# A change to a kernel

A Trainium2 kernel in raw Bass. Each change is traced through the code before it is run; then its result is given, and at the end why.

## The inputs

The reference program's inputs, by name, type and shape:

~~~text
L0_attn_a_x: float32 [4, 512, 128]
L0_attn_a_W: float32 [400, 128]
L0_attn_b_Wi: float32 [128, 128]
L0_attn_b_Wf: float32 [128, 128]
L0_attn_b_Wg: float32 [128, 128]
L0_attn_b_conv_i: float32 [128, 4]
L0_attn_b_conv_f: float32 [128, 4]
L0_attn_b_g_norm_weight: float32 [128]
L0_attn_b_Wo: float32 [128, 128]
L0_ffn_gate_w: float32 [8, 128]
L0_ffn_expert_bias: float32 [8]
L0_ffn_w1: float32 [8, 128, 352]
L0_ffn_w2: float32 [8, 352, 128]
L0_ffn_w3: float32 [8, 128, 352]
~~~

## The kernel

This version passes the check below. Parts that the changes do not touch are left out, as marked.

~~~python
from contextlib import ExitStack
import concourse.bass as bass
from concourse import mybir
F32 = mybir.dt.float32
BF16 = mybir.dt.bfloat16
I32 = mybir.dt.int32
U32 = mybir.dt.uint32
ALU = mybir.AluOpType
ACT = mybir.ActivationFunctionType
AX = mybir.AxisListType
ADD, SUB, MUL = ALU.add, ALU.subtract, ALU.mult
P = 128
B, T, C = 4, 512, 128
NT = B * T // P
TB = T // P
H, HS = 16, 8
VW = HS + 1
GH = 4
NG = H // GH
GROUPS = B * NG
NE, HID = 8, 352
HC = [(0, 128), (128, 128), (256, 96)]
HP = P * len(HC)
TOPK = 2
HT = NT // 2
JOBS = 23
ALL = 4 * JOBS
ROWS, OUTS = 12, 8
LN_EPS = 1e-5
LOG_EPS = 1e-7
CONV_K = 4
NEG = -1e30
OFF = [(i, j) for i in range(1, TB) for j in range(i)]
PAIR = {ij: n for n, ij in enumerate(OFF + [(j, j) for j in range(TB)])}
NOFF = len(OFF)
UNITS = 10
# ... lines 37 to 53 stand in the diff
    xs_d = [nc.dram_tensor(f"scaled_rows{m}", [HT * TOPK * P, C], F32, kind="Internal").ap() for m in range(4)]
    parts_d = nc.dram_tensor("parts", [2, 2, H, 5, HS, T], BF16, kind="Internal").ap()
    gates_d = nc.dram_tensor("gates", [B, 2, 3, H, T], BF16, kind="Internal").ap()
    yr_d = [nc.dram_tensor(f"token_out{m}", [(HT * TOPK + JOBS) * P, C], F32, kind="Internal").ap() for m in range(4)]
    with ExitStack() as ctx:
        def sb(name, shape, dt=F32):
            return ctx.enter_context(nc.sbuf_tensor(name, shape, dt))
        def sem(name):
            return ctx.enter_context(nc.semaphore(name))
        ps = ctx.enter_context(nc.psum_tensor("ps", [P, 8, 512], F32))
        ident = sb("ident", [P, P])
        identb = sb("identb", [P, P], BF16)
        tri = sb("tri", [P, P])
# ... lines 67 to 73 stand in the diff
        carry1 = sb("carry1", [P, NE, HT])
        zeros = sb("zeros", [P, C])
        mhalf = sb("mhalf", [P, HT])
        iolane = sb("iolane", [P, P])
        idhi = sb("idhi", [P, 1])
        idlo = sb("idlo", [P, TOPK, HT])
        idpad = sb("idpad", [P, JOBS])
        ebt = sb("ebt", [P, NE])
        WT = sb("WT", [P, 3 * C + H])
        gwT = sb("gwT", [P, NE])
        xt = sb("xt", [P, NT, C])
        xh = sb("xh", [P, NT, C])
        xT = sb("xT", [P, NT * P])
        xs = xT[:, :].rearrange("p (i k c) -> p i k c", i=HT, k=TOPK)
        st6 = sb("st6", [P, NT, 6])
        mv = sb("mv", [P, NT, 2])
        lnv = sb("lnv", [P, NT])
        lnr = sb("lnr", [P, NT])
        mneg = sb("mneg", [P, NT])
        shift = sb("shift", [P, NT])
        s_const = sem("s_const")
        s_x = sem("s_x")
        s_w = sem("s_w")
        s_eb = sem("s_eb")
        s_dve = sem("s_dve")
# ... lines 99 to 108 left out
        own = {"dve": (nc.vector, s_dve), "act": (nc.scalar, s_act), "pool": (nc.gpsimd, s_pool)}
        def link(ins, who="dve"):
            count[who] += 1
            engine, done = own[who]
            ins.then_inc(done, 1)
            engine.wait_ge(done, count[who])
# ... lines 115 to 117 left out
        def norm_number(n, b):
            return b if n == 0 else B + NORMS.index((n, b))
        def batch(b):
            return slice(TB * b, TB * b + TB)
        def norm_stats_half(hf):
            v = nc.vector
            t = slice(HT * hf, HT * hf + HT)
# ... lines 125 to 131 left out
        def norm_root_half(hf):
            g = nc.gpsimd
            t = slice(HT * hf, HT * hf + HT)
# ... lines 135 to 165 left out
        def norm_root(n, b):
            g = nc.gpsimd
            g.wait_ge(s_var, 2 + NORMS.index((n, b)) + 1)
            ins = g.tensor_tensor(lnr[:, batch(b)], lnv[:, batch(b)], mhalf[:, 0:TB], ALU.pow)
            if by_scalar(n, b):
                link(ins, who="pool")
                ins = g.tensor_tensor(shift[:, batch(b)], mneg[:, batch(b)], lnr[:, batch(b)], MUL)
            ins.then_inc(s_std, 1)
        def norm_apply(n, b):
            v = nc.vector
            v.wait_ge(s_xTp, norm_number(n - 1, b) + 1)
            v.wait_ge(s_std, 2 + NORMS.index((n, b)) + 1)
            for i in range(TB * b, TB * b + TB):
                v.tensor_scalar(xh[:, i, :], xt[:, i, :], mv[:, i, 0:1], lnr[:, i:i + 1], SUB, MUL).then_inc(s_norm, 1)
        def norm_scalar(b, k):
            a = nc.scalar
            a.wait_ge(s_xTp, norm_number(0, b) + 1)
            a.wait_ge(s_std, 2 + NORMS.index((1, b)) + 1)
            for i in range(TB * b + 2 * k, TB * b + 2 * k + 2):
                a.activation(xh[:, i, :], xt[:, i, :], ACT.Identity, bias=shift[:, i:i + 1], scale=lnr[:, i:i + 1]).then_inc(s_nact, 1)
        def turn_tensor(n, b, bank):
# ... lines 187 to 191 left out
            for k in range(TB):
                ins = pe.transpose(ps[:, bank, P * k:P * k + P], xh[:, TB * b + k, :], ident[:, :])
            ins.then_inc(s_xTp, 1)
        def turn_scalar(n, b, bank):
# ... lines 196 to 200 left out
            a.activation(xT[:, 512 * b:512 * b + 512], ps[:, bank, :], ACT.Copy).then_inc(s_xT, 1)
# ... lines 202 to 213 left out
        base = sb("base", [P, HT, NE])
        tiles = sb("tiles", [P, NE])
        ends = sb("ends", [P, NE])
        first = sb("first", [P, NE])
# ... lines 218 to 221 left out
        sloti = sb("sloti", [P, TOPK, HT], I32)
        jobi = sb("jobi", [P, TOPK, HT], I32)
# ... lines 224 to 228 left out
        padf = sb("padf", [P, JOBS])
        idh = sb("idh", [P, JOBS])
        id_in = sb("id_in", [P, 2, JOBS], U32)
        id_out = sb("id_out", [P, 2, JOBS], U32)
        jobf = sb("jobf", [P, JOBS])
        job_expert = sb("job_expert", [P, 2, JOBS], I32)
        room = sb("room", [P, (2 * B + B) * T])
        qk = room[:, 0:2 * B * T].rearrange("p (n b t) -> p n b t", n=2, b=B)
        gk = room[0:3 * H, 2 * B * T:3 * B * T].bitcast(BF16).rearrange("r (b n t) -> r b n t", b=B, n=2)
        w13 = room[:, 0:NE * 2 * HID].rearrange("p (e m h) -> p e m h", e=NE, m=2)
        room2 = sb("room2", [P, 2 * 3 * T])
        part = room2[:, :].bitcast(BF16).rearrange("p (a n k t) -> p a n k t", a=2, n=2, k=3)
        rest = sb("rest", [P, 2, T])
        inlane = rest[:, :, :].rearrange("p n t -> p (n t)").bitcast(BF16).rearrange("p (r l) -> p r l", r=TOPK * HT)
        tiled = sb("tiled", [P, ROWS * C])
        rows = tiled[:, :].rearrange("p (n c) -> p n c", n=ROWS)
        def gate_keys(G, r):
            own, n = slice(96, 102), T // 2
            free = xh[own, (2 + G % 2) * TB:(3 + G % 2) * TB, :].rearrange("p i c -> p (i c)")
            other = (WT[own, 0:n], keys[own, :]) if G % 2 else (tiled[own, 8 * C:8 * C + n], tiled[own, 8 * C + n:12 * C])
            return (free[:, 0:n], free[:, n:2 * n], *other)[r].bitcast(BF16)
        w2s = room2[:, 0:NE * len(HC) * C].rearrange("p (e k c) -> p e k c", e=NE, k=len(HC))
        att = ctx.enter_context(ExitStack())
        def asb(name, shape, dt=F32):
            return att.enter_context(nc.sbuf_tensor(name, shape, dt))
# ... lines 254 to 260 stand in the diff
        feps = asb("feps", [P, B])
        va = asb("va", [P, NT, H, VW])
        z = asb("z", [P, NT, H])
        az = asb("az", [P, NT, H])
        lg = asb("lg", [P, NT, H])
        Gt = asb("Gt", [P, B, TB, H])
        Ct = asb("Ct", [P, B, TB, H])
        dec = asb("dec", [P, B, NOFF, H])
        rowf = asb("rowf", [P, B, TB, H])
        vp = asb("vp", [P, 2, NOFF, H, VW])
        A = asb("A", [P, 3, 1024])
# ... lines 272 to 278 stand in the diff
        YS = asb("YS", [P, TB, H, VW])
        rn = asb("rn", [P, TB, H])
        s_wT = sem("s_wT")
        s_wTc = sem("s_wTc")
        s_qkp = sem("s_qkp")
        s_qk = sem("s_qk")
        s_vzp = sem("s_vzp")
        s_vz = sem("s_vz")
        s_l = sem("s_l")
        s_lg = sem("s_lg")
        s_gp = sem("s_gp")
        s_gt = sem("s_gt")
        s_dif = sem("s_dif")
        s_exp = sem("s_exp")
        s_gTp = sem("s_gTp")
        s_gT = sem("s_gT")
        s_g3 = sem("s_g3")
        s_mx = sem("s_mx")
        s_mxa = sem("s_mxa")
        s_fs = sem("s_fs")
        s_part = sem("s_part")
        s_gpart = sem("s_gpart")
        s_vp = sem("s_vp")
        s_store = sem("s_store")
        s_stack = [sem("s_stack0"), sem("s_stack1")]
        s_fill = sem("s_fill")
        s_keys = [sem("s_keys0"), sem("s_keys1")]
        s_zb = sem("s_zb")
        s_S = sem("s_S")
        s_A = sem("s_A")
        s_Q = sem("s_Q")
        s_D = sem("s_D")
# ... lines 311 to 323 stand in the diff
        def proj_sync():
            sp = nc.sync
            for b in range(B):
                sp.dma_start(xt[:, TB * b:TB * b + TB, :], x_rows[:, TB * b:TB * b + TB, :]).then_inc(s_x, 16)
            sp.dma_start(Wrows[:, :, :], W[0:3 * C, :].rearrange("(n p) c -> p n c", p=P)).then_inc(s_w, 16)
            sp.dma_start(Wgr[:, :], W[3 * C:3 * C + H, :]).then_inc(s_w, 16)
            sp.dma_start(gwr[:, :], gate_w).then_inc(s_w, 16)
            sp.dma_start(ebt[:, :], ebias.partition_broadcast(P)).then_inc(s_eb, 16)
        def fill_sync():
            sp = nc.sync
            sp.wait_ge(s_const, 4)
            for t in (QS, KS):
                rows96 = t[72:96].rearrange("p s h t -> p (s h t)").bitcast(F32).rearrange("p (n c) -> p n c", c=C)
                sp.dma_start(rows96, bc(zeros[0:24, :].unsqueeze(1), [24, rows96.shape[1], C])).then_inc(s_fill, 16)
            wide = KS[96:102].rearrange("p s h t -> p (s h t)").bitcast(F32).rearrange("p (n c) -> p n c", c=C)
            sp.dma_start(wide, bc(zeros[0:6, :].unsqueeze(1), [6, wide.shape[1], C])).then_inc(s_fill, 16)
            gates = QS[96:102].rearrange("p s h (n c) -> p (s h n) c", c=P)
            sp.dma_start(gates, bc(onesb[0:6, :].unsqueeze(1), [6, gates.shape[1], P])).then_inc(s_fill, 16)
        def keys_sync(G):
            sp, b = nc.sync, G // NG
            if G < 2:
                sp.wait_ge(s_vzp, 3 + G)
                for r in range(GH):
                    gates = gate_keys(G, r)[0:3].rearrange("p (n c) -> p n c", c=P)
                    sp.dma_start(gates, bc(onesb[0:3, :].unsqueeze(1), [3, gates.shape[1], P])).then_inc(s_keys[G], 16)
            else:
                sp.wait_ge(s_D, GH * (G - 1))
            for r in range(GH):
                sp.dma_start(gate_keys(G, r)[3:6], gates_d[b, 1, :, GH * (G % NG) + r, :]).then_inc(s_keys[G % 2], 16)
        def stack_sync(n):
            sp, b, half, slot = nc.sync, n // 2, n % 2, n % 2
            if half == 0:
                sp.wait_ge(s_part, PARTS * (b + 1))
                if b >= 2:
                    sp.wait_ge(s_stack[0], STACKS * (b - 1))
                    sp.wait_ge(s_stack[1], STACKS * (b - 1))
                for which, pieces in ((0, 3), (1, 5)):
                    for k in range(pieces):
                        sp.dma_start(parts_d[b % 2, which, :, k, :, :], part[:, b % 2, which, k % 3, :]).then_inc(s_store, 16)
                sp.wait_ge(s_gpart, b + 1)
                sp.dma_start(gates_d[b].rearrange("n k h t -> (k h) n t"), gk[:, b]).then_inc(s_store, 16)
                sp.wait_ge(s_store, STORES * (b + 1))
            if n >= 2:
                sp.wait_ge(s_S, PAIRS * 2 * (n - 1))
                sp.wait_ge(s_D, 8 * (n - 1))
            heads = slice(8 * half, 8 * half + 8)
            for k in range(3):
                sp.dma_start(QS[24 * k:24 * k + 24, slot, :, :],
                             parts_d[b % 2, 0, heads, 0:3, :, :].rearrange("h k d t -> (k d) h t")).then_inc(s_stack[slot], 16)
                sp.dma_start(KS[24 * k:24 * k + 24, slot, :, :],
                             parts_d[b % 2, 1, heads, k:k + 3, :, :].rearrange("h k d t -> (k d) h t")).then_inc(s_stack[slot], 16)
# ... lines 375 to 380 stand in the diff
                link(g.memset(t[:], v), who="pool")
            def triangle(t, op, fill, base, pattern, cm):
                g.affine_select(out=t[:], in_=t[:], compare_op=op, fill=fill, base=base,
                                pattern=pattern, channel_multiplier=cm).then_inc(s_const, 1)
            part1(ident, 0.0)
            triangle(ident, ALU.not_equal, 1.0, 0, [[-1, P]], 1)
            part1(tri, 1.0)
            triangle(tri, ALU.is_ge, 0.0, 0, [[1, P]], -1)
            g.memset(zeros[:, :], 0.0).then_inc(s_const, 1)
            g.memset(onesb[:, :], 1.0).then_inc(s_const, 1)
            g.memset(ones[:, :], 1.0).then_inc(s_const, 1)
            g.memset(va[:, :, :, HS:VW], 1.0).then_inc(s_const, 1)
            link(g.memset(mhalf[:, :], -0.5), who="pool")
            norm_root_half(0)
# ... lines 395 to 401 stand in the diff
            triangle(trib, ALU.is_ge, 0.0, -1, [[1, P]], -1)
            g.iota(iom8[:, :], [[1, NE]], base=-8, channel_multiplier=0, allow_small_or_imprecise_dtypes=True).then_inc(s_const, 1)
            g.iota(iojob[:, :], [[1, JOBS]], base=0, channel_multiplier=0, allow_small_or_imprecise_dtypes=True).then_inc(s_const, 1)
            g.iota(io128[:, :], [[P, HT]], base=0, channel_multiplier=0, allow_small_or_imprecise_dtypes=True).then_inc(s_const, 1)
            g.iota(iolane[:, :], [[1, P]], base=0, channel_multiplier=0, allow_small_or_imprecise_dtypes=True).then_inc(s_const, 1)
            g.iota(idhi[:, :], [[1, 1]], base=HT * TOPK, channel_multiplier=HT * TOPK, allow_small_or_imprecise_dtypes=True).then_inc(s_const, 1)
            g.iota(idpad[:, :], [[P, JOBS]], base=HT * TOPK * (P + 1), channel_multiplier=1, allow_small_or_imprecise_dtypes=True).then_inc(s_const, 1)
            g.iota(idlo[:, :, :], [[1, TOPK], [TOPK, HT]], base=0, channel_multiplier=0, allow_small_or_imprecise_dtypes=True).then_inc(s_const, 1)
            part1(carry1, 1.0)
            g.memset(carry1[:, :, 0:1], 0.0).then_inc(s_const, 1)
            bound_pool(1)
            for n in range(NOFF):
                decayed_pool(0, n)
        def bound_pool(hf):
            g = nc.gpsimd
            g.wait_ge(s_mx, 4 * (hf + 1))
            b2 = slice(2 * hf, 2 * hf + 2)
            g.partition_all_reduce(mxa[:, b2, :].rearrange("p b n -> p (b n)"), mx[:, b2, :].rearrange("p b n -> p (b n)"),
                                   P, bass.bass_isa.ReduceOp.max).then_inc(s_mxa, 1)
        def weights_tensor():
            pe = nc.tensor
            pe.wait_ge(s_const, 1)
            pe.wait_ge(s_w, 48)
            for n in range(3):
                pe.transpose(ps[:, 7, P * n:P * n + P], Wrows[:, n, :], ident[:, :])
            pe.transpose(ps[:, 7, 3 * P:3 * P + H], Wgr[:, :], ident[0:H, 0:H])
            pe.transpose(ps[:, 7, 3 * P + H:3 * P + H + NE], gwr[:, :], ident[0:NE, 0:NE]).then_inc(s_wT, 1)
# ... lines 429 to 432 left out
        def proj_tensor(b):
# ... lines 434 to 442 left out
            if b:
                pe.wait_ge(s_vz, 2 * b)
            for t in range(TB):
                i = TB * b + t
                ins = pe.matmul(ps[:, 4 + t // 2, 256 * (t % 2):256 * (t % 2) + C + H], xT[:, P * i:P * i + P],
                                WT[:, 2 * C:3 * C + H], start=True, stop=True)
            ins.then_inc(s_vzp, 1)
        def gates_tensor(hf):
            pe = nc.tensor
            pe.wait_ge(s_lg, hf + 1)
            pe.wait_ge(s_const, 5)
            if hf:
                pe.wait_ge(s_gt, 1)
            for o, m in ((0, tri), (HT * H, ones)):
                ins = pe.matmul(ps[:, 6, o:o + HT * H], m[:, :], lg[:, HT * hf:HT * hf + HT, :].rearrange("p t h -> p (t h)"),
# ... lines 458 to 460 left out
            pe.wait_ge(s_const, 8)
            for b in range(2 * hf, 2 * hf + 2):
# ... lines 463 to 466 left out
                for i in range(TB):
                    ins = pe.matmul(ps[0:3 * H, 7, P * i:P * i + P], G3[:, b % 2, i, :, :].rearrange("p k h -> p (k h)"), identb[:, :],
                                    start=True, stop=True)
                ins.then_inc(s_gTp, 1)
        def proj_scalar(b):
            a = nc.scalar
            if b == 0:
                a.wait_ge(s_wT, 1)
                a.activation(WT[:, :], ps[:, 7, 0:3 * C + H], ACT.Copy).then_inc(s_wTc, 1)
                a.activation(gwT[:, :], ps[:, 7, 3 * C + H:3 * C + H + NE], ACT.Copy).then_inc(s_wTc, 1)
# ... lines 477 to 481 left out
            a.wait_ge(s_const, 6)
            for t in range(0, TB, 2):
                i = TB * b + t
                src = ps[:, 4 + t // 2, :].rearrange("p (n c) -> p n c", n=2)
                for k in range(2):
                    a.activation(va[:, i + k, :, 0:HS], src[:, k, 0:C].rearrange("p (h d) -> p h d", h=H), ACT.Copy)
                a.activation(z[:, i:i + 2, :], src[:, :, C:C + H], ACT.Copy).then_inc(s_vz, 1)
        def gates_scalar(hf):
            a = nc.scalar
            t = slice(HT * hf, HT * hf + HT)
            a.wait_ge(s_vz, 4 * (hf + 1))
            link(a.activation(az[:, t], z[:, t], ACT.Abs), who="act")
            link(a.activation(az[:, t], az[:, t], ACT.Exp, scale=-1.0), who="act")
            a.activation(az[:, t], az[:, t], ACT.Ln, bias=1.0).then_inc(s_l, 1)
        def decays_scalar(hf):
            a = nc.scalar
            b2 = slice(2 * hf, 2 * hf + 2)
            a.wait_ge(s_dif, hf + 1)
            a.activation(dec[:, b2], dec[:, b2], ACT.Exp).then_inc(s_exp, 1)
            a.activation(rowf[:, b2, 1:TB, :], rowf[:, b2, 1:TB, :], ACT.Exp).then_inc(s_exp, 1)
        def gates_vector(hf):
            v = nc.vector
            t = slice(HT * hf, HT * hf + HT)
            b2 = slice(2 * hf, 2 * hf + 2)
# ... lines 506 to 508 left out
            own, whole = (ps[:, 6, o:o + HT * H].rearrange("p (b t h) -> p b t h", b=2, t=TB) for o in (0, HT * H))
            v.tensor_copy(Gt[:, b2, 0, :], own[:, :, 0])
# ... lines 511 to 513 left out
            v.tensor_tensor(Gt[:, b2, 1:TB, :], Ct[:, b2, 1:TB, :], own[:, :, 1:TB], ADD).then_inc(s_gt, 1)
# ... lines 515 to 523 left out
            for i in range(1, TB):
                v.tensor_tensor(dec[:, b2, n:n + i, :], bc(Ct[:, b2, i:i + 1, :], [P, 2, i, H]), Gt[:, b2, 0:i, :], SUB)
                n += i
            v.tensor_tensor(rowf[:, b2, 1:TB, :], Gt[:, b2, 1:TB, :], Ct[:, b2, 1:TB, :], SUB).then_inc(s_dif, 1)
        def gate_rows_vector(b):
            v = nc.vector
            v.wait_ge(s_gTp, b + 1)
            v.tensor_copy(gk[:, b, 0, :], ps[0:3 * H, 7, :]).then_inc(s_gT, 1)
# ... lines 532 to 539 left out
        def bound_scale_vector(hf):
            v = nc.vector
            b2 = slice(2 * hf, 2 * hf + 2)
# ... lines 543 to 575 left out
        def decayed_pool(b, n):
            g = nc.gpsimd
            if n == 0:
                g.wait_ge(s_exp, 2 * (b // 2) + 2)
                g.wait_ge(s_vz, 2 * b + 2)
                if b >= 2:
                    g.wait_ge(s_pv, 2 * NG * (b - 1))
            j = OFF[n][1]
            g.tensor_tensor(vp[:, b % 2, n, :, :], va[:, TB * b + j, :, :],
                            bc(dec[:, b, n, :].unsqueeze(2), [P, H, VW]), MUL).then_inc(s_vp, 1)
        AT_OFF, AT_DIA = PAIRS + 3, PAIRS + 4
        AT_TAKE_OFF, AT_TAKE_DIA = PAIRS + 2, PAIRS + 3
        AT_TURN_OFF, AT_TURN_DIA = 2 * PAIRS + 1, 2 * PAIRS + 2
        LAST = PAIRS * (GROUPS + 1) + 4
        AT_NORMAL = (8, 9, 10)
        def at(U, offset, stage):
            G, n = divmod(U - offset, PAIRS)
            if 0 <= G < GROUPS and n == 0:
                stage(G)
        def heads_of(p):
            return [PLAN[u][1] for u in (2 * p, 2 * p + 1) if PLAN[u][0] == "diag"]
        def hold_tensor(U):
            free = ((0, "turn0", None, 0), (IN_HEADS["turn0"] + 3, "turn1", s_xT, norm_number(1, 0) + 1),
                    (IN_HEADS["softmax"] + 3, "ranks", s_rd, 1), (IN_HEADS["slots"] + 3, "number", s_rk, 1),
                    (IN_HEADS["ids"] + 3, "turn2", s_id, 1), (IN_HEADS["turn2"] + 3, "turn3", s_xT, norm_number(1, 2) + 1))
            for lo, piece, done, count in free:
                if not lo <= U <= IN_HEADS.get(piece, PAIRS * GROUPS):
# ... lines 603 to 609 stand in the diff
            n, half = 2 * b + g // 2, g % 2
            slot = n % 2
            U = PAIRS * G + p
            if p == 0 and half == 0:
                pe.wait_ge(s_stack[slot], STACKS * (b + 1))
            if p == 0:
                pe.wait_ge(s_keys[G % 2], 16 * GH * (G // 2 + 2))
            if U >= 2:
                pe.wait_ge(s_A, U - 1)
            for u in (2 * p, 2 * p + 1):
                kind, r = PLAN[u]
                bank = ps[:, BK_S + 2 * (U % 2) + u % 2, :]
                def block(col, width, r, j, t0):
                    h = 4 * half + r
                    return pe.matmul(bank[:, col:col + width], KS[:, slot, h, P * j:P * j + P],
# ... lines 625 to 631 stand in the diff
                else:
                    block(0, 256, r, 1, 2 * P)
                    ins = block(256, 256, r + 1, 1, 2 * P)
            ins.then_inc(s_S, 1)
            hold_tensor(U)
            for r in heads_of(p):
                hh = GH * G + r
                if hh:
                    pe.wait_ge(s_E, hh)
# ... lines 641 to 650 stand in the diff
            pe.wait_ge(s_vp, NOFF * (b + 1))
            pe.wait_ge(s_Q, PAIRS * (G + 1))
            if G:
# ... lines 654 to 662 stand in the diff
            b, g = divmod(G, NG)
# ... lines 664 to 674 stand in the diff
            pe.wait_ge(s_Od if part2 else s_Oo, G + 1)
            bank = BK_DIA if part2 else BK_OFF
            for k in range(4) if part2 else range(3):
                ins = pe.transpose(ps[:, bank, P * k:P * k + P], OT[:, (3 if part2 else 0) + k, :], ident[:, :])
            ins.then_inc(s_OT, 1)
        def heads_tensor():
            pe = nc.tensor
            pe.wait_ge(s_gT, B)
            pe.wait_ge(s_vz, 2 * B)
            pe.wait_ge(s_zb, 2)
            pe.wait_ge(s_fill, 64)
            pe.wait_ge(s_const, 8)
            for U in range(LAST):
                if U < PAIRS * GROUPS:
                    scores_tensor(*divmod(U, PAIRS))
                at(U, AT_OFF, off_sums_tensor)
                at(U, AT_DIA, diagonal_sums_tensor)
                at(U, AT_TURN_OFF, lambda G: turn_sums_tensor(G, False))
                at(U, AT_TURN_DIA, lambda G: turn_sums_tensor(G, True))
                prepare_heads_tensor(U)
                if U in TAIL:
                    job_tensor(TAIL.index(U))
        def heads_vector():
            v = nc.vector
            v.wait_ge(s_vz, 2 * B)
            for k in (BK_OFF, BK_DIA):
                v.memset(ps[:, k, :], 0.0).then_inc(s_zb, 1)
            for U in range(LAST):
                if U < PAIRS * GROUPS:
                    v.wait_ge(s_S, U + 1)
# ... lines 705 to 711 stand in the diff
                b, k = divmod(U, PAIRS * NG)
                if b + 1 < B and k in (0, 3, 4, 7, 8):
                    parts_vector(b + 1, k)
                if b and k in AT_NORMAL:
                    normal_vector(b - 1, AT_NORMAL.index(k))
                prepare_heads_vector(U)
                if U in TAIL:
                    job_vector(TAIL.index(U))
        def combine_vector(G, part2):
            v = nc.vector
            b, g = divmod(G, NG)
            v.wait_ge(s_OT, 2 * G + 1 + part2)
            turned = ps[:, BK_DIA if part2 else BK_OFF, :].rearrange("p (k r c) -> p k r c", r=GH, c=32)[:, :, :, 0:VW]
            hs = slice(GH * g, GH * g + GH)
            if not part2:
                v.tensor_tensor(tmp[:], turned[:, 0:3], bc(rowf[:, b, 1:TB, hs].unsqueeze(3), [P, 3, GH, VW]), MUL).then_inc(s_Y, 1)
                return
            v.wait_ge(s_Y, 2 * G + 1)
            link(v.tensor_copy(YS[:, 0, hs, :], turned[:, 0]))
            v.tensor_tensor(YS[:, 1:TB, hs, :], turned[:, 1:4], tmp[:], ADD).then_inc(s_Y, 1)
            v.wait_ge(s_Y, 2 * G + 2)
            if g == NG - 1 and b == B - 1:
                for n in range(3):
                    normal_vector(b, n)
        def normal_vector(b, n):
            v = nc.vector
            if n == 0:
                link(v.reciprocal(rn[:, :, :], YS[:, :, :, HS]))
            if n == 1:
                link(v.tensor_tensor(YS[:, :, :, 0:HS], YS[:, :, :, 0:HS], bc(rn[:, :, :].unsqueeze(3), [P, TB, H, HS]), MUL))
            if n == 2:
                xb = xt[:, TB * b:TB * b + TB, :].rearrange("p t (h d) -> p t h d", h=H)
                v.tensor_tensor(xb, xb, YS[:, :, :, 0:HS], ADD).then_inc(s_xa, 1)
                v.wait_ge(s_xa, b + 1)
        def square_scalar(G, p):
            a = nc.scalar
            U = PAIRS * G + p
# ... lines 749 to 755 stand in the diff
            hh = GH * G + r
# ... lines 757 to 763 stand in the diff
            if G:
                a.wait_ge(s_OT, 2 * G - 1 + diagonal)
            if diagonal:
                a.activation(OT[:, 3:7, :].rearrange("p k t -> p (k t)"), ps[:, BK_DIA, :], ACT.Copy).then_inc(s_Od, 1)
            else:
                a.activation(OT[:, 0:3, :].rearrange("p k t -> p (k t)"), ps[:, BK_OFF, P:512], ACT.Copy).then_inc(s_Oo, 1)
        def heads_scalar():
            a = nc.scalar
            a.wait_ge(s_fs, 2)
            for U in range(LAST):
                prepare_heads_scalar(U, True)
                if U < PAIRS * GROUPS:
                    G, p = divmod(U, PAIRS)
                    for r in heads_of(p):
                        gate_scalar(G, r)
                    square_scalar(G, p)
                b, k = divmod(U, PAIRS * NG)
                if b + 1 < B and k in (1, 2, 5, 6):
                    parts_scalar(b + 1, k)
                at(U, AT_TAKE_OFF, lambda G: take_sums_scalar(G, False))
                at(U, AT_TAKE_DIA, lambda G: take_sums_scalar(G, True))
                prepare_heads_scalar(U, False)
                if U in TAIL:
                    job_scalar(TAIL.index(U))
        def heads_pool():
            g = nc.gpsimd
            for G in range(GROUPS):
                for r in range(GH):
                    u = PLAN.index(("diag", r))
# ... lines 793 to 799 stand in the diff
                    if 0 <= n < NOFF and G // NG + 1 < B:
                        decayed_pool(G // NG + 1, n)
        att.close()
        turned = sb("turned", [P, 2, 4, P])
        silu = sb("silu", [P, 2, HID])
        hid = sb("hid", [P, 2, HP])
        ysb = sb("ysb", [P, OUTS, C])
        win = sb("win", [P, 3, C])
        wout = sb("wout", [P, C])
        gn = sb("gn", [P, 1])
        gnh = sb("gnh", [P, 1])
        cw = sb("cw", [P, 2, CONV_K])
        yb = sb("yb", [P, 2, TB, TOPK, C])
        th = sb("th", [P, 2, T])
        fg = sb("fg", [P, 2, T])
        si = sb("si", [P, 2, T])
        sg = sb("sg", [P, 2, T])
        ui = sb("ui", [P, 2, T])
        rec = sb("rec", [P, 2, T])
        osq = sb("osq", [P, 2, T])
        og = sb("og", [P, 2, T])
        msq = sb("msq", [P, B, TB])
        rms = sb("rms", [P, B, TB])
        s_ww = sem("s_ww")
        s_lgp = sem("s_lgp")
# ... lines 825 to 867 left out
        BK_A, BK_B, BK_R, BK_Y, BK_F, BK_I, BK_X = 0, 1, 3, 4, 5, 6, 7
        TAIL = [81, 83, 85, 87]
        IN_HEADS = {'sums0': 31, 'moments0': 32, 'apply0': (34, 35), 'turn0': 37, 'sums1': 51, 'moments1': 52, 'apply1': (54, 55),
                    'turn1': 57, 'logits': 58,
                    'softmax': 59, 'exp': 60, 'top': 61, 'first': 62, 'second': 63, 'ranks': 64, 'weigh': 64, 'scale0': 65,
# ... lines 873 to 876 left out
        IN_FIRST = {'stats': 4, 'apply': 5, 'turn': 6, 'logits': 7, 'softmax': 8, 'exp': 8, 'top': 9, 'first': 10, 'second': 11,
                    'ranks': 12, 'weigh': 12, 'scale': (12, 13), 'slots': 13, 'spread': 14, 'lanes': (15, 16), 'number': 17,
                    'ids': 17, 'experts': 18, 'taps': 19}
        def later(first, scale):
            at = {'add x': (0, 1), 'stats x': (1, 2), 'apply x': (2, 3), 'turn x': (3, 4), 'project': (4, 6), 'taps': (4, 6),
# ... lines 882 to 884 left out
                  'logits': 15, 'softmax': 15, 'exp': 15, 'top': 16, 'first': 16, 'second': 17, 'ranks': 18, 'weigh': 17,
                  'scale': scale, 'slots': 18, 'spread': 19, 'lanes': (19, 20), 'number': 20, 'ids': 20, 'experts': 20,
                  'root x': (-2, -1), 'rms': (6, 8), 'root y': (8, 10)}
            return {k: tuple(n + first for n in slots) if type(slots) is tuple else slots + first for k, slots in at.items()}
# ... lines 889 to 896 left out
        def bank_x_tensor(*which):
            n = X_USES.index(which)
# ... lines 899 to 912 left out
        def weights_sync():
            sp = nc.sync
            sp.wait_ge(s_part, PARTS * B)
            sp.wait_ge(s_store, STORES * B)
# ... lines 917 to 945 left out
        def prepare_scalar(m, stage):
            a = nc.scalar
            if stage == "exp":
                a.wait_ge(s_rd, m + 1)
                a.activation(L8[:], L8[:], ACT.Exp).then_inc(s_re, 1)
# ... lines 951 to 961 left out
        def prepare_vector(m, stage):
# ... lines 963 to 970 left out
            if stage == "softmax":
                v.wait_ge(s_lgp, m + 1)
                if m == 0:
                    v.wait_ge(s_eb, 16)
                    v.wait_ge(s_const, NCONST)
# ... lines 976 to 984 left out
            for k in range(TOPK):
                if stage != ("first", "second")[k]:
# ... lines 987 to 992 left out
                if k == 0:
                    link(v.scalar_tensor_tensor(V8[:], oh[:, 0], NEG, V8[:], MUL, ADD))
# ... lines 995 to 1000 left out
            if stage == "slots":
# ... lines 1002 to 1010 left out
                link(v.tensor_tensor(first[:, :], ends[:, :], tiles[:, :], SUB))
                link(v.tensor_tensor(cumE[:], cumE[:], totE[:], SUB))
                link(v.scalar_tensor_tensor(cumE[:], bc(first[:, :].unsqueeze(2), [P, NE, HT]), float(P), cumE[:], MUL, ADD))
                v.tensor_tensor(base[:], rank, cumE[:].rearrange("p e t -> p t e"), ADD).then_inc(s_rk, 1)
                v.wait_ge(s_rk, m + 1)
            if stage == "spread":
                link(v.tensor_tensor(Q16[:], oh[:], both(base[:]), MUL))
# ... lines 1018 to 1028 left out
            for k in range(TOPK):
                if stage != f"lanes{k}":
                    continue
                half = [P, HT, P]
                v.tensor_tensor(inlane[:, HT * k:HT * k + HT, :], bc(iolane[:, :].unsqueeze(1), half),
                                bc(lane[:, k, :].unsqueeze(2), half), ALU.is_equal).then_inc(s_lane, 1)
# ... lines 1035 to 1042 left out
            if stage == "experts":
                link(v.tensor_tensor(cmpj[:], bc(iojob[:, :].unsqueeze(2), [P, JOBS, NE]), bc(ends[:, :].unsqueeze(1), [P, JOBS, NE]), ALU.is_ge))
# ... lines 1045 to 1047 left out
        VECTOR_STAGES = ("softmax", "top", "first", "second", "weigh", "slots", "spread", "spread2", "lanes0", "lanes1", "ids", "experts")
# ... lines 1049 to 1055 left out
        def prepare_heads_scalar(U, exp):
# ... lines 1057 to 1060 left out
            for b in range(3):
                if not exp and U in IN_HEADS[f"apply{b}"]:
                    norm_scalar(b, IN_HEADS[f"apply{b}"].index(U))
# ... lines 1064 to 1078 left out
        def prepare_heads_pool(hh):
            if hh in ROOTS_IN_HEADS:
                norm_root(1, ROOTS_IN_HEADS[hh])
            if hh >= FIRST_FETCH:
                gather_pool(hh - FIRST_FETCH)
# ... lines 1084 to 1089 left out
        def gather_pool(J):
# ... lines 1091 to 1095 left out
            if J == 0:
                g.wait_ge(s_store, STORES * B)
# ... lines 1098 to 1185 left out
        def job_tensor(J):
            pe = nc.tensor
            m, s = divmod(J, JOBS)
            if J == 0:
                pe.wait_ge(s_ww, 16 * 5)
                pe.wait_ge(s_A, PAIRS * GROUPS)
                pe.wait_ge(s_E, GROUPS * GH)
# ... lines 1193 to 1301 left out
        def job_vector(J):
            v = nc.vector
            m, s = divmod(J, JOBS)
            if J == 0:
                v.wait_ge(s_D, GROUPS * GH)
# ... lines 1307 to 1360 left out
        def rec_sync():
            sp = nc.sync
            sp.wait_ge(s_S, PAIRS * GROUPS)
            sp.wait_ge(s_D, GROUPS * GH)
# ... lines 1365 to 1374 left out
        def project_tensor(b):
# ... lines 1376 to 1379 left out
            for k, bank in enumerate((BK_F, BK_I)):
# ... lines 1381 to 1384 left out
                pe.matmul(ps[:, bank, :], win[:, k, :], xT[:, T * b:T * b + T], start=True, stop=True).then_inc(s_raw, 1)
            bank_x_tensor("gate", b)
            pe.matmul(ps[:, BK_X, :], win[:, 2, :], xT[:, T * b:T * b + T], start=True, stop=True).then_inc(s_raw, 1)
        def taps_scalar(b):
# ... lines 1389 to 1394 left out
            for k, (bank, to) in enumerate(((BK_F, fg), (BK_I, ui))):
                a.wait_ge(s_raw, 3 * b + k + 1)
                a.activation(to[:, b % 2, :], ps[:, bank, :], ACT.Copy, scale=cw[:, k, CONV_K - 1:CONV_K]).then_inc(s_tap, 1)
            a.wait_ge(s_raw, 3 * b + 3)
            a.activation(sg[:, b % 2, :], ps[:, BK_X, :], ACT.Silu).then_inc(s_sg, 1)
        def conv_vector(b, k):
            v = nc.vector
            bank, to, done = ((BK_F, fg, s_cf), (BK_I, ui, s_ci))[k]
            v.wait_ge(s_tap, 2 * b + k + 1)
            for d in range(1, CONV_K):
                tap = cw[:, k, CONV_K - 1 - d:CONV_K - d]
                ins = v.scalar_tensor_tensor(to[:, b % 2, d:T], ps[:, bank, 0:T - d], tap, to[:, b % 2, d:T], MUL, ADD)
# ... lines 1407 to 1437 left out
        def squares_scalar(b):
# ... lines 1439 to 1442 left out
            a.activation(osq[:, b % 2, :], rec[:, b % 2, :], ACT.Square, scale=0.5).then_inc(s_sq, 1)
# ... lines 1444 to 1482 left out
                for k in range(2):
                    if s == at["rms"][k]:
                        rms_pool(2 * m - 2 + k)
        def fetch_behind(J):
            m, s = divmod(J, JOBS)
            return (J - ROWS, max(17 + s // 2, J - 9), max(2 * JOBS - 1, J - 9), max(3 * JOBS - 3 + s // 2, J - 9))[m]
        def jobs_pool():
            fetched = ROWS
            for J in range(ALL):
                m, s = divmod(J, JOBS)
                if s == 0:
                    between_pool(m, -1)
                return_pool(J)
                between_pool(m, s)
                while fetched < ALL and J >= fetch_behind(fetched):
                    gather_pool(fetched)
                    fetched += 1
        block = ctx.enter_context(nc.Block())
        @block.sync
        def _(sp):
            proj_sync()
            fill_sync()
            sp.wait_ge(s_fill, 64)
            for n in range(2 * B):
# ... lines 1507 to 1512 stand in the diff
            back_sync(0, 0)
            back_sync(0, 1)
            scaled_sync(2)
            back_sync(0, 2)
            back_sync(0, 3)
            scaled_sync(3)
            for b in range(B):
                back_sync(1, b)
                if b % 2:
                    for b2 in (b - 1, b):
                        sp.wait_ge(s_xm, B + b2 + 1)
                        sp.dma_start(out_rows[:, batch(b2), :], xt[:, batch(b2), :]).then_inc(s_out, 16)
            sp.wait_ge(s_out, 16 * B)
        @block.gpsimd
        def _(g):
            const_pool()
            heads_pool()
            for J in range(GROUPS * GH - FIRST_FETCH, ROWS):
                gather_pool(J)
            jobs_pool()
        @block.scalar
        def _(a):
            proj_scalar(0)
            proj_scalar(1)
# ... lines 1537 to 1545 left out
        @block.tensor
# ... lines 1547 to 1558 left out
        @block.vector
# ... lines 1560 to 1584 left out
def kernel(**inputs):
# ... lines 1586 to 1595 left out
    args.append(nc.dram_tensor("out_0_dram", (B, T, C), F32, kind="ExternalOutput").ap())
# ... lines 1597 to 1599 left out
~~~

## The check

Each version is built for the chip and then run in the instruction-level simulator with its race detector on. The run must end, and the outputs must be finite and agree with the reference within bounds. A version can fail by a data race, a semaphore race, a deadlock, NaN or inf, wrong values, a read of memory that it has not written, or a refusal by the build. The simulator fills memory that was never written with NaN and refuses most reads of bytes that still belong to an earlier tile.

## Change 1, to the kernel above

~~~diff
--- before.py
+++ after.py
@@ -37,17 +37,21 @@
 PAIRS = UNITS // 2
 def unit_plan():
     plan = []
-    for r in range(0, GH, 2):
-        plan += [("diag", r), ("far", r), ("diag", r + 1), ("far", r + 1), ("mid", r)]
-    return plan
+    for r in range(GH):
+        plan += [("far", r), ("diag", r)]
+    return plan + [("mid", 0), ("mid", 2)]
 PLAN = unit_plan()
-def block_at(r, i, j):
-    if i == j:
-        return PLAN.index(("diag", r)), P * j
+HP2 = P // 2
+DIAG = 3 * P
+PAIR_COLS = [512 + DIAG] * GH + [2 * 512]
+PP_COLS = sum(PAIR_COLS)
+def unit_start(u):
+    return sum(PAIR_COLS[:u // 2]) + 512 * (u % 2)
+def block_at(i, j, r):
     if j == 1:
-        return PLAN.index(("mid", r - r % 2)), 256 * (r % 2) + P * (i - 2)
+        return unit_start(PLAN.index(("mid", r - r % 2))) + 256 * (r % 2) + P * (i - 2)
     u = PLAN.index(("far", r))
-    return (u, P * (i - 1)) if j == 0 else (u, 384)
+    return unit_start(u) + (P * (i - 1) if j == 0 else 384)
 def build(nc, x, W, Wi, Wf, Wg, conv_i, conv_f, gnw, Wo, gate_w, ebias, w1, w2, w3, out):
     x_rows = x.rearrange("b (t p) c -> p (b t) c", p=P)
     out_rows = out.rearrange("b (t p) c -> p (b t) c", p=P)
@@ -67,7 +71,7 @@
         ones = sb("ones", [P, P])
         trib = sb("trib", [P, P], BF16)
         onesb = sb("onesb", [P, P], BF16)
-        negmask = sb("negmask", [P, TB, P], BF16)
+        negmask = sb("negmask", [P, DIAG], BF16)
         iom8 = sb("iom8", [P, NE])
         iojob = sb("iojob", [P, JOBS])
         io128 = sb("io128", [P, HT])
@@ -254,7 +258,8 @@
         keys = asb("keys", [P, T // 2])
         QS = asb("QS", [102, 2, 8, T], BF16)
         KS = asb("KS", [102, 2, 8, T], BF16)
-        PP = asb("PP", [P, 2, UNITS, 512])
+        PP = asb("PP", [P, 2, PP_COLS])
+        va2 = asb("va2", [P, B, 2, H, VW])
         mx = asb("mx", [P, B, 2])
         mxa = asb("mxa", [P, B, 2])
         fs = asb("fs", [P, B])
@@ -272,7 +277,7 @@
         Wrows = A[:, 0, 0:3 * C].rearrange("p (n c) -> p n c", n=3)
         Wgr = A[0:H, 0, 3 * C:4 * C]
         gwr = A[0:NE, 0, 4 * C:5 * C]
-        E = asb("E", [P, 4, 512])
+        E = asb("E", [P, 4, DIAG])
         G3 = E[:, 0, 0:3 * TB * H].bitcast(BF16).rearrange("p (b i k h) -> p b i k h", b=2, i=TB, k=3)
         OT = asb("OT", [P, 7, P])
         tmp = asb("tmp", [P, 3, GH, VW])
@@ -311,13 +316,14 @@
         s_E = sem("s_E")
         s_PD = sem("s_PD")
         s_pv = sem("s_pv")
+        s_v2 = sem("s_v2")
         s_Oo = sem("s_Oo")
         s_Od = sem("s_Od")
         s_OT = sem("s_OT")
         s_Y = sem("s_Y")
         s_xa = sem("s_xa")
         BK_S, BK_D, BK_OFF, BK_DIA, BK_T = 0, 4, 5, 6, 7
-        NCONST = 17
+        NCONST = 18
         PARTS = 9
         STACKS = 16 * 7
         STORES = 16 * 9
@@ -375,6 +381,12 @@
             sp.dma_start(QS[96:99, slot, :, :], gates_d[b, 0, :, heads, :]).then_inc(s_stack[slot], 16)
             keys_sync(2 * n)
             keys_sync(2 * n + 1)
+        def values_sync():
+            sp = nc.sync
+            sp.wait_ge(s_vz, 2 * B)
+            for b in range(B):
+                for k in range(2):
+                    sp.dma_start(va2[HP2:P, b, k], va[0:HP2, TB * b + 2 * k + 1]).then_inc(s_v2, 16)
         def const_pool():
             g = nc.gpsimd
             def part1(t, v):
@@ -395,7 +407,12 @@
             part1(identb, 0.0)
             triangle(identb, ALU.not_equal, 1.0, 0, [[-1, P]], 1)
             part1(negmask, 0.0)
-            triangle(negmask, ALU.is_ge, NEG, 0, [[0, TB], [1, P]], -1)
+            link(g.affine_select(out=negmask[:, :], in_=negmask[:, :], compare_op=ALU.is_ge, fill=NEG, base=HP2,
+                                 pattern=[[0, DIAG // HP2], [1, HP2]], channel_multiplier=-1), who="pool")
+            first = negmask[0:HP2, 2 * P:DIAG]
+            g.affine_select(out=first, in_=first, compare_op=ALU.is_ge, fill=NEG, base=0,
+                            pattern=[[0, 2], [1, HP2]], channel_multiplier=-1).then_inc(s_const, 1)
+            g.memset(va2[0:HP2], 0.0).then_inc(s_const, 1)
             norm_root_half(1)
             bound_pool(0)
             part1(trib, 1.0)
@@ -603,7 +620,7 @@
                     continue
                 if done is not None:
                     nc.tensor.wait_ge(done, count)
-                nc.tensor.matmul(ps[:, BK_T, :], identb[:, :], negmask[:, :, :].rearrange("p j t -> p (j t)"), start=True, stop=True)
+                nc.tensor.matmul(ps[:, BK_T, 0:DIAG], identb[:, :], negmask[:, :], start=True, stop=True)
         def scores_tensor(G, p):
             pe = nc.tensor
             b, g = divmod(G, NG)
@@ -625,7 +642,11 @@
                                      QS[:, slot, h, t0:t0 + width], start=True, stop=True)
                 if kind == "diag":
                     for j in range(TB):
-                        ins = block(P * j, P, r, j, P * j)
+                        block(HP2 * j, HP2, r, j, P * j + HP2)
+                    for j in range(TB):
+                        h = 4 * half + r
+                        ins = pe.matmul(bank[HP2 * (j % 2):HP2 * (j % 2) + HP2, 2 * P + HP2 * (j // 2):2 * P + HP2 * (j // 2) + HP2],
+                                        KS[:, slot, h, P * j:P * j + HP2], QS[:, slot, h, P * j:P * j + HP2], start=True, stop=True)
                 elif kind == "far":
                     block(0, 384, r, 0, P)
                     ins = block(384, P, r, 2, 3 * P)
@@ -641,10 +662,13 @@
                 h = 4 * half + r
                 dst = ps[:, BK_D, :]
                 for j in range(TB):
-                    pe.matmul(dst[:, P * j:P * j + P], gate_keys(G, r)[:, P * j:P * j + P], QS[96:102, slot, h, P * j:P * j + P],
-                              start=(j == 0), stop=False, skip_group_check=True)
-                pe.matmul(dst, identb[:, :], negmask[:, :, :].rearrange("p j t -> p (j t)"), start=False, stop=True,
-                          skip_group_check=True).then_inc(s_D, 1)
+                    pe.matmul(dst[:, HP2 * j:HP2 * j + HP2], gate_keys(G, r)[:, P * j:P * j + P],
+                              QS[96:102, slot, h, P * j + HP2:P * j + P], start=(j == 0), stop=False, skip_group_check=True)
+                for j in range(TB):
+                    pe.matmul(dst[HP2 * (j % 2):HP2 * (j % 2) + HP2, 2 * P + HP2 * (j // 2):2 * P + HP2 * (j // 2) + HP2],
+                              gate_keys(G, r)[:, P * j:P * j + HP2], QS[96:102, slot, h, P * j:P * j + HP2],
+                              start=False, stop=False, skip_group_check=True)
+                pe.matmul(dst[:, 0:DIAG], identb[:, :], negmask[:, :], start=False, stop=True, skip_group_check=True).then_inc(s_D, 1)
         def off_sums_tensor(G):
             pe = nc.tensor
             b, g = divmod(G, NG)
@@ -654,9 +678,9 @@
                 pe.wait_ge(s_Y, 2 * G - 1)
             for n, (i, j) in enumerate(OFF):
                 for r in range(GH):
-                    u, col = block_at(r, i, j)
+                    col = block_at(i, j, r)
                     ins = pe.matmul(ps[32 * r:32 * r + VW, BK_OFF, P * i:P * i + P], vp[:, b % 2, n, GH * g + r, :],
-                                    PP[:, G % 2, u, col:col + P], start=(n == 0), stop=False, skip_group_check=True)
+                                    PP[:, G % 2, col:col + P], start=(n == 0), stop=False, skip_group_check=True)
             ins.then_inc(s_pv, 1)
         def diagonal_sums_tensor(G):
             pe = nc.tensor
@@ -664,11 +688,21 @@
             pe.wait_ge(s_PD, GH * (G + 1))
             if G:
                 pe.wait_ge(s_Y, 2 * G)
+            if G == 0:
+                pe.wait_ge(s_const, 9)
+                pe.wait_ge(s_v2, 32 * B)
             for j in range(TB):
                 for r in range(GH):
-                    u, col = block_at(r, j, j)
-                    ins = pe.matmul(ps[32 * r:32 * r + VW, BK_DIA, P * j:P * j + P], va[:, TB * b + j, GH * g + r, :],
-                                    PP[:, G % 2, u, col:col + P], start=(j == 0), stop=False, skip_group_check=True)
+                    col = unit_start(PLAN.index(("diag", r))) + HP2 * j
+                    pe.matmul(ps[32 * r:32 * r + VW, BK_DIA, P * j + HP2:P * j + P], va[:, TB * b + j, GH * g + r, :],
+                              PP[:, G % 2, col:col + HP2], start=(j == 0), stop=False, skip_group_check=True)
+            for j in range(TB):
+                own = slice(0, P if j % 2 else HP2)
+                for r in range(GH):
+                    col = unit_start(PLAN.index(("diag", r))) + 2 * P + HP2 * (j // 2)
+                    values = va2[own, b, j // 2, GH * g + r, :] if j % 2 else va[own, TB * b + j, GH * g + r, :]
+                    ins = pe.matmul(ps[32 * r:32 * r + VW, BK_DIA, P * j:P * j + HP2], values,
+                                    PP[own, G % 2, col:col + HP2], start=False, stop=False, skip_group_check=True)
             ins.then_inc(s_pv, 1)
         def turn_sums_tensor(G, part2):
             pe = nc.tensor
@@ -705,7 +739,8 @@
                     if U >= 3:
                         v.wait_ge(s_Q, U - 2)
                     bank = BK_S + 2 * (U % 2)
-                    v.tensor_scalar(A[:, U % 3, :].bitcast(I32), ps[:, bank:bank + 2, :].rearrange("p k t -> p (k t)").bitcast(I32),
+                    n = PAIR_COLS[U % PAIRS]
+                    v.tensor_scalar(A[:, U % 3, 0:n].bitcast(I32), ps[:, bank:bank + 2, :].rearrange("p k t -> p (k t)")[:, 0:n].bitcast(I32),
                                     0x7fffffff, None, ALU.bitwise_and).then_inc(s_A, 1)
                 at(U, AT_TURN_OFF, lambda G: combine_vector(G, False))
                 at(U, AT_TURN_DIA, lambda G: combine_vector(G, True))
@@ -749,7 +784,8 @@
             a.wait_ge(s_A, U + 1)
             if G >= 2 and p == 0:
                 a.wait_ge(s_pv, 2 * (G - 1))
-            a.activation(PP[:, G % 2, 2 * p:2 * p + 2, :].rearrange("p k t -> p (k t)"), A[:, U % 3, :], ACT.Square,
+            at, n = unit_start(2 * p), PAIR_COLS[p]
+            a.activation(PP[:, G % 2, at:at + n], A[:, U % 3, 0:n], ACT.Square,
                          bias=feps[:, G // NG:G // NG + 1]).then_inc(s_Q, 1)
         def gate_scalar(G, r):
             a = nc.scalar
@@ -757,7 +793,7 @@
             a.wait_ge(s_D, hh + 1)
             if hh >= 4:
                 a.wait_ge(s_PD, hh - 3)
-            a.activation(E[:, hh % 4, :], ps[:, BK_D, :], ACT.Exp).then_inc(s_E, 1)
+            a.activation(E[:, hh % 4, :], ps[:, BK_D, 0:DIAG], ACT.Exp).then_inc(s_E, 1)
         def take_sums_scalar(G, diagonal):
             a = nc.scalar
             a.wait_ge(s_pv, 2 * G + 1 + diagonal)
@@ -793,7 +829,7 @@
                     hh = GH * G + r
                     g.wait_ge(s_E, hh + 1)
                     g.wait_ge(s_Q, PAIRS * G + u // 2 + 1)
-                    w = PP[:, G % 2, u, :]
+                    w = PP[:, G % 2, unit_start(u):unit_start(u) + DIAG]
                     g.tensor_tensor(w, w, E[:, hh % 4, :], MUL).then_inc(s_PD, 1)
                     prepare_heads_pool(hh)
                     n = GH * (G % NG) + r - GH - 2
@@ -1507,6 +1543,8 @@
                 if n == 2 * B - 1:
                     weights_sync()
                 stack_sync(n)
+                if n == 1:
+                    values_sync()
             scaled_sync(0)
             rec_sync()
             scaled_sync(1)
~~~

### Trace

1. The hunks, in order.
 - Plan: `PLAN` reordered, `PAIR_COLS`, `unit_start`, `block_at` now gives a column.
 - `negmask` becomes [P, 384]; `PP` [P, 2, PP_COLS]; new `va2`; `E` [P, 4, 384].
 - New `s_v2`; `NCONST` 18; new `values_sync`.
 - `const_pool`: two selects on `negmask`, memset of `va2[0:64]`.
 - `hold_tensor`: 384 columns in bank 7.
 - `scores_tensor`: diagonal unit split into half blocks, banks 0 to 3; gates split likewise in bank 4.
 - `off_sums_tensor` and `diagonal_sums_tensor`: new columns, new waits, `va2` operand, banks 5 and 6.
 - Vector abs, scalar square, exp and Pool product: new widths. `values_sync()` after `stack_sync(1)`.

2. Plan. `PLAN` is far0, diag0, far1, diag1, far2, diag2, far3, diag3, mid0, mid2: ten units, so `PAIRS` stays 5. `PAIR_COLS` = 896 four times, then 1024; `PP_COLS` = 4608. far r starts at 896r, diag r at 896r+512, mid0 at 3584, mid2 at 4096, and 4096+512 = 4608. `heads_of(p)` gives [0], [1], [2], [3], []. The old plan had diagonals at units 0, 2, 5, 7, hence the same pairs, so the s_D, s_E and s_PD rhythm is unchanged.

3. `block_at(i, j, r)` against the writers. far writes j=0 at 0..383 for i=1..3, read at P*(i-1); (3,2) sits at 384. mid writes r at 0 and r+1 at 256, read at 256*(r%2)+P*(i-2). All agree, and the call passes `(i, j, r)` in the new order.

4. Space. `PP` goes from 40960 to 36864 bytes, `E` from 8192 to 6144, `negmask` from 1024 to 768; `va2` adds 4·2·16·9·4 = 4608. The net change is -1792 bytes. `G3` needs 192 columns of `E[:, 0]`, below 384. After `att.close()`, `turned`, `silu`, `hid` and `ysb` take 14080 bytes from the start, over `keys` and `QS`, whose places precede `PP`. The printed later buffers, about 57 KB in all, reach into `PP` (33792 to 70656) but not past it. Lines 825 to 867 are left out, so anything further is not judged.

5. Mask. First select: value 64 + c - p in each of six 64-column blocks. Columns 0..255 hold queries 64+c against keys p, so keeping value >= 0 is causal. In columns 256..383, partitions 64..127 hold key p-64 and query c, again 64 + c - p. Partitions 0..63 need c - p, which the second select with base 0 applies over two blocks. The first select is linked, so the second sees its result. Does the 2-D view of 384 columns suit a two-entry pattern of 6 × 64? The element counts agree (384, and 128 for the second); the Trainium skill does not say whether the builder wants equal ranks. This stays a small risk.

6. s_const. ident 1, tri 2, zeros 3, onesb 4, ones 5, va 6, identb 7, negmask 8, va2 9, trib 10, iom8 11, iojob 12, io128 13, iolane 14, idhi 15, idpad 16, idlo 17, carry1 18 = `NCONST`. `pe.wait_ge(s_const, 8)` still covers the mask, and `pe.wait_ge(s_const, 9)` the zeros of `va2`. The local `first` in `const_pool` does not disturb the outer tensor.

7. Scores. For pair 0, bank 0 holds far0 and bank 1 diag0. Full blocks write columns 0..255 on all partitions. The j loop then writes (partitions, columns): j=0 (0..63, 256..319), j=1 (64..127, 256..319), j=2 (0..63, 320..383), j=3 (64..127, 320..383). The vector read of 896 columns meets only written bytes. Each matmul has start=True and none accumulates, so clearing of bits is harmless. `ins` ends as the last matmul; the Trainium skill's TensorE page says matmuls complete in program order, so s_S covers all. Outputs at partition 64 with M=64 start on a column tile boundary, and all use row start 0.

8. Gates, bank 4. j=0 with start=True and M=128 clears bits of all four quadrants. The other full blocks and four half blocks hit columns whose bits are clear on their quadrants, so they overwrite. Is any half block hit after its quadrant's bit is set? j=0 and j=1 share columns 256..319 but sit on quadrants 0,1 and 2,3, so no. The mask matmul over 0:384 then adds. Operands start at partition 96 with K=6 on both sides, and the output at 64 is a legal column position. `E` reads exactly 384.

9. Diagonal sums, bank 6. In the first loop j=0 starts each quadrant r once; columns P*j+64..P*j+127 are written. The second loop writes P*j..P*j+63, bits clear, overwriting. Even j: `va[0:64]` with `PP[0:64]`, K=64 on both. Odd j: `va2[0:128]` with `PP[0:128]`; the upper half holds odd-block values, while the lower half is zero times finite even-block products. That is the correct sum. Do K=64 and K=128 form different row tiles colliding in one bank? Both start at row 0 and share rows 0..63, so they are not the disjoint row tiles of the PSUM page's warning.

10. `va2` writers. `values_sync` copies `va[0:64, TB*b+2k+1]` to `va2[64:128, b, k]`, which `va2[own, b, j // 2]` picks for j=1, 3. Its source is complete: the scalar queue waits s_const 6 (ones), copies values, then raises s_vz; `sp.wait_ge(s_vz, 2 * B)` is 8, the final count. Eight DMAs give 128 = `32 * B`, one wait on the full total, so no partial fill can pass it. The memset touches other partitions, so it does not race.

11. Deadlock? `values_sync` comes after `stack_sync(1)`, which runs keys_sync(2) (s_D >= 4) and keys_sync(3) (s_D >= 8). The PE queue waits for s_v2 in `diagonal_sums_tensor(0)` at U = 9. s_D reaches 8 with head 7, issued in `scores_tensor(1, 3)`, U = 8. That matmul needs s_E >= 7, and head 6's exp needs s_PD >= 3, which Pool gives from pair squares already made. So sync is released before U = 9 blocks. keys_sync(1), needed at U = 5, is inside `stack_sync(0)`. The cycle does not close, though the margin is a single pair.

12. Remaining widths. Abs writes `A[:, U % 3, 0:n]` with n = `PAIR_COLS[U % PAIRS]`, and square reads the same n into `unit_start(2 * p)`: 0, 896, 1792, 2688, 3584. Local `at` shadows the helper only inside `square_scalar`, which never calls it. Pool multiplies 384 columns at `unit_start(u)` after s_Q >= PAIRS*G + r + 1. Reuse of a `PP` half stays behind s_pv, whose last increment is on the last matmul reading `va2`. `hold_tensor` only narrows its write.

13. Weighing. No fault was found. The riskiest new access is the PE read of `va2`, closed by `pe.wait_ge(s_v2, 32 * B)` with s_D = 8 reached at U = 8. What remains is builder acceptance of the select pattern's rank and of the mixed tile shapes. The forecast is a pass.

Verdict before the run: it passes the check (chance of passing: 81 in 100).

### Result

The version passed the check. It also gave the right result on a Trainium2 chip.

## Why change 1 passed

A near version failed with a data race:

~~~text
PsumBankConflict: PSUM bank conflict (core 0): PE WRITE(ps) and the earlier PE WRITE(ps) both use PSUM bank 6, partitions 0-31, and nothing orders them: the earlier instruction is PE instruction #276 and engine PE is only synchronized with PE instructions through #230. PSUM collision: two Tensor Engine matmuls from different row tiles (stationary operands at SBUF partitions 0 and 64, tiling mode 64x32) write the same PSUM bank quadrant (partitions 0-8 and 0-8) without ordering. The PE array runs different row tiles of one tiling mode concurrently; on trn2 this is NRT error 1004 (PSUM_COLLISION) at 4 or more fp32 columns per matmul and silently wrong sums at 1-2 columns.
[cut]
~~~

From that version to this one:

~~~diff
--- before.py
+++ after.py
@@ -324,5 +324,5 @@
         s_xa = sem("s_xa")
         BK_S, BK_D, BK_OFF, BK_DIA, BK_T = 0, 4, 5, 6, 7
-        NCONST = 17
+        NCONST = 18
         PARTS = 9
         STACKS = 16 * 7
@@ -413,4 +413,5 @@
             g.affine_select(out=first, in_=first, compare_op=ALU.is_ge, fill=NEG, base=0,
                             pattern=[[0, 2], [1, HP2]], channel_multiplier=-1).then_inc(s_const, 1)
+            g.memset(va2[0:HP2], 0.0).then_inc(s_const, 1)
             norm_root_half(1)
             bound_pool(0)
@@ -689,4 +690,5 @@
                 pe.wait_ge(s_Y, 2 * G)
             if G == 0:
+                pe.wait_ge(s_const, 9)
                 pe.wait_ge(s_v2, 32 * B)
             for j in range(TB):
@@ -696,5 +698,5 @@
                               PP[:, G % 2, col:col + HP2], start=(j == 0), stop=False, skip_group_check=True)
             for j in range(TB):
-                own = slice(HP2 * (j % 2), HP2 * (j % 2) + HP2)
+                own = slice(0, P if j % 2 else HP2)
                 for r in range(GH):
                     col = unit_start(PLAN.index(("diag", r))) + 2 * P + HP2 * (j // 2)
~~~

Diagonal sums put even-block and odd-block products into one bank. Key halves of odd blocks lie at partitions 64 to 127, while the bank-6 output for head `r` stays at `32 * r` for every `j`. The near version used `slice(HP2 * (j % 2), HP2 * (j % 2) + HP2)`, giving stationary operands 0..63 and 64..127.

The message states the rule: PE "runs different row tiles of one tiling mode concurrently" (64x32 here), and both wrote bank 6, partitions 0-8. The PSUM skill page says the same of row tiles; PE queue order does not separate them.

In the passing version `own = slice(0, P if j % 2 else HP2)` makes the odd operand span partitions 0..127, so no stationary operand starts at 64. The added lower half of `PP` holds the even block's product, so `g.memset(va2[0:HP2], 0.0)` must cancel it. It raises s_const to 9, and `pe.wait_ge(s_const, 9)` orders the read. The upper half, copied from `va`, waits on `32 * B` = 128, from eight DMAs. Without the memset those bytes would be unwritten (not run).

The trace in hindsight. The forecast was right. Step 9 decided it: it asked whether the K=64 and K=128 matmuls form different row tiles and closed on both starting at row 0, with the lower half zeroed. Steps 6, 10 and 11 recount correctly: memset is increment 9, copies total 128, and s_D reaches 8 at U = 8, before the s_v2 wait at U = 9. Step 4 assumes an allocator order that is not printed, and lines 825 to 867 are left out. The pass settles its space doubt and step 5's doubt about the select pattern's rank; the correct chip run also clears the mixed 64 and 128 row shapes for this kernel.

To carry over. When a matmul is split into partition halves that write the same PSUM bank and quadrant, check the start partitions of the stationary operands: halves at 0 and 64 of one tiling mode collide without ordering. If a half is widened to all rows instead, check that the added rows are zeroed and waited for.
